# A change to a kernel

A Trainium2 kernel in Tile for eight cores. Each change is traced through the code before it is run; then its result is given, and at the end why.

## The inputs

From the reference program:

~~~python
kernel_name = 'mk_decoder_postln_d1_seqx_r8_4e3a69'
~~~

The reference program's inputs, by name, type and shape, before any split over the cores:

~~~text
x: bfloat16 [64, 128, 128]
ctx_768: bfloat16 [64, 77, 96]
L0_attn_Wq: bfloat16 [128, 128]
L0_attn_bq: bfloat16 [128]
L0_attn_Wk: bfloat16 [128, 128]
L0_attn_bk: bfloat16 [128]
L0_attn_Wv: bfloat16 [128, 128]
L0_attn_bv: bfloat16 [128]
L0_attn_Wo: bfloat16 [128, 128]
L0_attn_bo: bfloat16 [128]
L0_xattn_Wq: bfloat16 [128, 128]
L0_xattn_bq: bfloat16 [128]
L0_xattn_Wk: bfloat16 [96, 128]
L0_xattn_bk: bfloat16 [128]
L0_xattn_Wv: bfloat16 [96, 128]
L0_xattn_bv: bfloat16 [128]
L0_ffn_w_router: bfloat16 [128, 8]
L0_ffn_w_gating: bfloat16 [128, 8]
L0_ffn_w_gate: bfloat16 [8, 128, 512]
L0_ffn_w_up: bfloat16 [8, 128, 512]
L0_ffn_w_down: bfloat16 [8, 512, 128]
~~~

## The kernel

This version passes the check below.

~~~python
from concourse import mybir
import concourse.bass as bass
from concourse.masks import make_identity
BF = mybir.dt.bfloat16
F32 = mybir.dt.float32
ALU = mybir.AluOpType
ACT = mybir.ActivationFunctionType
AX = mybir.AxisListType
ALLC = ("core_a", "core_b", "hbm")
def input_shard_spec():
    return {"x": (ALLC, None, None), "ctx_768": (ALLC, None, None)}
PRIO = {'xt0': 10, 'w12': 11, 'xa0': 12, 'vl0': 13, 'vd0': 14, 'w0': 15, 'k0': 16, 'ql0': 17, 'qa0': 18, 'u0': 19, 'u1': 20, 'xt1': 21, 'xa4': 22, 'vl1': 23, 'xa8': 24, 'vd1': 25, 'k1': 26, 'w34': 27, 'res': 28, 'xp0': 29, 'xv0': 30, 'ql1': 31, 'qa4': 32, 'qa8': 33, 'u2': 34, 'u3': 35, 'u4': 36, 'xp1': 37, 'xv1': 38, 'c1': 39, 'c2': 40, 'c3': 41, 'ffn': 42, 'c0': 5, 'ex': 3}
WINDOWS = [(6, ((1, 1), (2, 0))), (20, ((2, 1), (3, 0))), (32, ((3, 1),))]
BUFS = {"A": 3, "g": 2, "u": 2, "acc": 1}
EARLY = {(0, 0), (0, 1), (1, 0)} | {("unit", i) for i in range(10)}
class Order:
    SLACK = 0.2
    LAT = {"PE": 0.2, "ACT": 0.13, "DVE": 0.13, "POOL": 0.15, "DMA": 0.0, "NONE": 0.0}
    def __init__(self, bufs, arrivals):
        self.bufs, self.tok = bufs, dict(arrivals)
        self.free = {e: 0.0 for e in self.LAT}
        self.ring = {t: [] for t in bufs}
        self.where, self.live, self.gate = {}, [], lambda kind, at: 0.0
        self.warm = False
        self.note = lambda kind: None
    def took(self, tag, tile):
        self.where[id(tile)] = (tag, len(self.ring[tag]), tile)
        self.ring[tag].append(None)
    def add(self, gen, prio, at=0.0):
        st = {"gen": gen, "prio": prio, "ready": at, "end": at, "last": None}
        self.advance(st)
        return st
    def advance(self, st):
        try:
            st["op"] = next(st["gen"])
            if st not in self.live:
                self.live.append(st)
        except StopIteration:
            if st in self.live:
                self.live.remove(st)
    def start(self, st):
        op = st["op"]
        t = max(st["end"] if st["last"] == op["eng"] else st["ready"], self.free[op["eng"]])
        for n in op["need"]:
            if n not in self.tok:
                return None
            t = max(t, self.tok[n])
        want = {}
        for tag in op["alloc"]:
            i = len(self.ring[tag]) + want.get(tag, 0) - self.bufs[tag]
            want[tag] = want.get(tag, 0) + 1
            if i >= 0:
                if self.ring[tag][i] is None:
                    return None
                t = max(t, self.ring[tag][i])
        if op["kind"]:
            d = self.gate(op["kind"], st)
            if d is None:
                return None
        return t
    def go(self):
        while self.live:
            by = {}
            for st in self.live:
                t = self.start(st)
                if t is not None:
                    by.setdefault(st["op"]["eng"], []).append((t, st["prio"], st))
            assert by, [(s["op"]) for s in self.live]
            best = None
            for eng, cand in by.items():
                first = min(c[0] for c in cand)
                pick = min((c for c in cand if c[0] <= first + self.SLACK), key=lambda c: (c[1], c[0]))
                if best is None or first < best[0]:
                    best = (first, pick[2], pick[0])
            _, st, t = best
            op = st["op"]
            dur = op["dur"] * (0.6 if self.warm and op["eng"] == "PE" else 1.0)
            end = t + dur
            if op["eng"] not in ("DMA", "NONE"):
                self.free[op["eng"]] = end
            seen = end + self.LAT[op["eng"]]
            st["ready"] = seen
            st["end"], st["last"] = end, op["eng"]
            for tile in op["free"]:
                tag, i, _ = self.where[id(tile)]
                self.ring[tag][i] = seen
            self.now = seen
            self.advance(st)
            if op["done"]:
                self.tok[op["done"]] = seen
            self.note(op["kind"])
def op(eng, dur, need=(), alloc=(), free=(), done=None, kind=None):
    return dict(eng=eng, dur=dur, need=list(need), alloc=list(alloc), free=free, done=done, kind=kind)
def kernel(tc, ins, outs):
    nc = tc.nc
    V, S, G, T = nc.vector, nc.scalar, nc.gpsimd, nc.tensor
    out = outs[0]
    NB, GB, NG = 8, 2, 4
    PADT = 144
    sc1 = 8 ** -0.5
    sc2 = 128 ** -0.5
    def behind(later, earlier):
        tc.add_manual_dep(later.ins, earlier.ins.name,
                          mybir.DependencyInfo(mybir.DependencyClass.Sync, mybir.DependencyReason.DATA),
                          reason="DMA bandwidth order")
    with (
        tc.sbuf_pool(name="const", bufs=1) as cp,
        tc.sbuf_pool(name="work", bufs=4) as wp,
        tc.sbuf_pool(name="hbuf", bufs=6) as hp,
        tc.psum_pool(name="ps", bufs=1) as pp,
        tc.tile_pool(name="dram", bufs=1, space=bass.MemoryType.DRAM) as dp,
    ):
        order = Order(BUFS, {"x0": 2.9, "x1": 5.0, "w12": 3.2, "w0": 3.8, "w34": 5.5, "ctx": 5.0, "wkvx": 7.5, "bq": 4.0,
                             "bvq": 8.5, "bo": 9.0, "bvx": 9.5, "wr": 10.5})
        def ps(tag, shape, dt=F32):
            t = pp.tile(shape, dt, tag=tag, bufs=BUFS[tag], name=tag)
            order.took(tag, t)
            return t
        x_sb = cp.tile([128, NB, 128], BF, name="x_sb")
        xv = ins["x"][:].rearrange("b t d -> t b d")
        wnat = cp.tile([128, 5, 128], BF, name="wnat")
        cols = cp.tile([128, 3], BF, name="cols")
        ctx_sb = cp.tile([77, NB, 96], BF, name="ctx_sb")
        wkx = cp.tile([96, 128], BF, name="wkx")
        wvx = cp.tile([96, 128], BF, name="wvx")
        bo_bc = cp.tile([128, 128], BF, name="bo_bc")
        bvx_bc = cp.tile([128, 128], BF, name="bvx_bc")
        wr = cp.tile([128, 16], BF, name="wr")
        wg = cp.tile([128, 8, 512], BF, name="wg")
        wu = cp.tile([128, 8, 512], BF, name="wu")
        wd = cp.tile([128, 8, 4, 128], BF, name="wd")
        nc.sync.dma_start(out=x_sb[:, 0:4], in_=xv[:, 0:4])
        nc.scalar.dma_start(out=wnat[:, 2, :], in_=ins["L0_attn_Wv"][:, :])
        nc.sync.dma_start(out=wnat[:, 1, :], in_=ins["L0_attn_Wk"][:, :])
        nc.scalar.dma_start(out=wnat[:, 0, :], in_=ins["L0_attn_Wq"][:, :])
        nc.sync.dma_start(out=x_sb[:, 4:8], in_=xv[:, 4:8])
        nc.scalar.dma_start(out=cols[:, 0:1], in_=ins["L0_attn_bq"][:].unsqueeze(1))
        nc.sync.dma_start(out=ctx_sb[:], in_=ins["ctx_768"][:].rearrange("b t d -> t b d"))
        nc.sync.dma_start(out=wnat[:, 3, :], in_=ins["L0_attn_Wo"][:, :])
        nc.sync.dma_start(out=wnat[:, 4, :], in_=ins["L0_xattn_Wq"][:, :])
        ident = cp.tile([128, 128], BF, name="ident")
        make_identity(nc, ident[:])
        maskh = cp.tile([128, 16], F32, name="maskh")
        G.memset(maskh[:], 1.0)
        G.affine_select(out=maskh[:], in_=maskh[:], compare_op=ALU.is_ge, fill=0.0, base=0,
                        pattern=[[-8, 16]], channel_multiplier=1)
        G.affine_select(out=maskh[:], in_=maskh[:], compare_op=ALU.is_ge, fill=0.0, base=7,
                        pattern=[[8, 16]], channel_multiplier=-1)
        nhalf = cp.tile([128, GB], F32, name="nhalf")
        G.memset(nhalf[:], -0.5)
        perm = cp.tile([128, 3, 3, 16], BF, name="perm")
        V.memset(perm[:, 2], 0.0)
        V.tensor_copy(out=perm[:, 0:2], in_=ident[:, 0:96].rearrange("p (c i d) -> p c d i", c=2, d=3))
        V.tensor_copy(out=perm[:, 2, :, 0:10], in_=ident[:, 96:126].rearrange("p (i d) -> p d i", d=3))
        V.tensor_copy(out=perm[:, 2, 0:2, 10], in_=ident[:, 126:128])
        NSL = (8, 10)
        vl = [cp.tile([128, 16, NSL[q], 9], BF, name=f"vl{q}") for q in range(2)]
        vh = [cp.tile([128, 2, 8, NSL[q] * 9], BF, name=f"vh{q}") for q in range(2)]
        vb = [cp.tile([128, 2, 4, 8, NSL[q] * 9], BF, name=f"vb{q}") for q in range(2)]
        V.memset(vl[0][:, :, :, 8:9], 1.0)
        Kbd = cp.tile([128, 8, NB, PADT], BF, name="Kbd")
        G.memset(Kbd[:, :, 0:4, 128:PADT], 0.0)
        mask8 = cp.tile([128, 8], F32, name="mask8")
        V.tensor_tensor(out=mask8[:], in0=maskh[:, 0:8], in1=maskh[:, 8:16], op=ALU.add)
        mask4 = cp.tile([128, 4], F32, name="mask4")
        V.tensor_reduce(out=mask4[:], in_=mask8[:].rearrange("p (a b) -> p a b", b=2), axis=AX.X, op=ALU.add)
        QeL = cp.tile([128, NB, 4, 2, 16], BF, name="QeL")
        QoL = cp.tile([128, NB, 4, 2, 16], BF, name="QoL")
        QeA = cp.tile([128, 36, 2, 16], BF, name="QeA")
        QoA = cp.tile([128, 36, 2, 16], BF, name="QoA")
        V.memset(QeL[:, :, :, 1, :], 0.0)
        V.memset(QoL[:, :, :, 0, :], 0.0)
        V.memset(QeA[:, :, 1, :], 0.0)
        V.memset(QoA[:, :, 0, :], 0.0)
        NS = 8
        PTe = cp.tile([128, NS, 2, 4, 2, 16], BF, name="PTe")
        PTo = cp.tile([128, NS, 2, 4, 2, 16], BF, name="PTo")
        G.memset(PTe[:, :, :, :, 1, :], 0.0)
        G.memset(PTo[:, :, :, :, 0, :], 0.0)
        G.memset(Kbd[:, :, 4:8, 128:PADT], 0.0)
        G.memset(vl[1][:, :, :, 8:9], 1.0)
        G.memset(vl[1][:, :, 9, 0:8], 0.0)
        nc.gpsimd.dma_start(out=wkx[:], in_=ins["L0_xattn_Wk"][:, :])
        nc.gpsimd.dma_start(out=wvx[:], in_=ins["L0_xattn_Wv"][:, :])
        for i, n in ((1, "L0_attn_bv"), (2, "L0_xattn_bq")):
            nc.gpsimd.dma_start(out=cols[:, i:i + 1], in_=ins[n][:].unsqueeze(1))
        nc.gpsimd.dma_start(out=bo_bc[:], in_=ins["L0_attn_bo"][:].partition_broadcast(128))
        nc.gpsimd.dma_start(out=bvx_bc[:], in_=ins["L0_xattn_bv"][:].partition_broadcast(128))
        nc.gpsimd.dma_start(out=wr[:, 0:8], in_=ins["L0_ffn_w_router"][:, :])
        nc.gpsimd.dma_start(out=wr[:, 8:16], in_=ins["L0_ffn_w_gating"][:, :])
        xT = cp.tile([128, NB, 16, 8], BF, name="xT")
        xA = cp.tile([128, 9, 16, 8], BF, name="xA")
        wT = cp.tile([128, 5, 128], BF, name="wT")
        wqT, wkT, wvT, woT, wqxT = [wT[:, i, :] for i in range(5)]
        pf = perm[:].rearrange("p c d i -> p (c d) i")
        def ck(ap):
            return ap.rearrange("p b k c -> p b c k")
        def xtrans(q):
            yield op("PE", 0.43, need=[f"x{q}"], alloc="A")
            p = ps("A", [128, 4, 8, 16], BF)
            for b in range(4):
                T.transpose(p[:, b].rearrange("p c k -> p (c k)"), x_sb[:, 4 * q + b, :], ident[:])
            yield op("DVE", 0.6, free=[p], done=f"xT{q}")
            V.tensor_copy(out=xT[:, 4 * q:4 * q + 4], in_=p[:].rearrange("p b c k -> p b k c"))
        def xdil(t0, t1, tok, need):
            yield op("PE", 0.15 * (t1 - t0), need=need, alloc="u")
            p = ps("u", [128, 4, 8, 16])
            for t in range(t0, t1):
                j = 0
                while j < 8:
                    b, a = divmod(8 * t + j, 9)
                    w = min(9 - a, 8 - j)
                    T.matmul(p[:, t - t0, j:j + w, :], lhsT=x_sb[:, b, :], rhs=pf[:, a:a + w, :], start=True, stop=True)
                    j += w
            yield op("ACT", 0.05 + 0.11 * (t1 - t0), free=[p], done=tok)
            S.copy(out=xA[:, t0:t1], in_=p[:, 0:t1 - t0].rearrange("p t j i -> p t i j"))
        def wtrans(lst, tok):
            yield op("PE", 0.11 * len(lst), need=[tok], alloc="A")
            p = ps("A", [128, len(lst), 128], BF)
            for j, i in enumerate(lst):
                T.transpose(p[:, j, :], wnat[:, i, :], ident[:])
            yield op("DVE", 0.07 + 0.07 * len(lst), free=[p], done="T" + tok)
            V.tensor_copy(out=wT[:, lst[0]:lst[-1] + 1, :], in_=p[:])
        UNITS = [[("L", 0), ("L", 1), ("A", 0), ("A", 1)], [("A", 2), ("L", 2), ("L", 3), ("A", 3)],
                 [("A", 4), ("L", 4), ("L", 5), ("A", 5)], [("L", 6), ("L", 7), ("A", 6), ("A", 7)], [("A", 8)]]
        OI, SL = {}, {}
        for i, u in enumerate(UNITS):
            for j, tl in enumerate(u):
                OI[tl] = 4 * i + j
        for b in range(8):
            SL[("L", b)] = b % 4
        for t in range(9):
            SL[("A", t)] = 4 + t if t < 4 else t
        def weights(last):
            for e in range(0, 8, 2):
                for d in (
                    nc.sync.dma_start(out=wg[:, e:e + 2], in_=ins["L0_ffn_w_gate"][e:e + 2].rearrange("e h f -> h e f")),
                    nc.sync.dma_start(out=wu[:, e:e + 2], in_=ins["L0_ffn_w_up"][e:e + 2].rearrange("e h f -> h e f")),
                    nc.sync.dma_start(out=wd[:, e:e + 2],
                                      in_=ins["L0_ffn_w_down"][e:e + 2].rearrange("e (c p) h -> p e c h", p=128)),
                ):
                    behind(d, last)
        def vlocal(q):
            yield op("PE", 0.43, need=[f"xT{q}", "Tw12"], alloc="g")
            pv = ps("g", [128, 4, 128])
            for j in range(4):
                T.matmul(pv[:, j, :], lhsT=xT[:, 4 * q + j].rearrange("p k c -> p (k c)"), rhs=wvT, start=True, stop=True)
            yield op("DVE", 0.6, free=[pv], done=f"vl{q}")
            V.tensor_copy(out=vl[q][:, :, 0:4, 0:8], in_=pv[:].rearrange("p t (h d) -> p h t d", h=16))
        def vdil(q):
            for t0, t1 in (((0, 4),) if q == 0 else ((4, 8), (8, 9))):
                yield op("PE", 0.11 * (t1 - t0), need=[f"xA{t0}", "Tw12"], alloc="g")
                pv = ps("g", [128, 4, 128])
                for t in range(t0, t1):
                    T.matmul(pv[:, t - t0, :], lhsT=xA[:, t].rearrange("p k c -> p (k c)"), rhs=wvT, start=True, stop=True)
                s0 = SL[("A", t0)]
                yield op("ACT", 0.05 + 0.11 * (t1 - t0), free=[pv])
                S.copy(out=vl[q][:, :, s0:s0 + t1 - t0, 0:8],
                       in_=pv[:, 0:t1 - t0].rearrange("p t (h d) -> p h t d", h=16))
            yield op("DMA", 6.3, need=[f"vl{q}"])
            dv = dp.tile([16, 16, 8, NSL[q] * 9], BF, name=f"dv{q}")
            nc.sync.dma_start(out=dv[:].rearrange("h k c f -> (k c) h f"),
                              in_=vl[q][:].rearrange("p h s d -> p h (s d)"))
            nc.sync.dma_start(out=vh[q][:].rearrange("p a c f -> p a (c f)"),
                              in_=dv[:].rearrange("(a h) k c f -> (h k) a (c f)", a=2))
            for v in range(4):
                yield op("DVE", 0.43 + 0.07 * q, done=f"vb{q}" if v == 3 else None)
                last = V.tensor_scalar(out=vb[q][:, :, v], in0=vh[q][:], scalar1=mask4[:, v:v + 1], scalar2=None,
                                       op0=ALU.mult)
                if q == 1 and v == 0:
                    weights(last)
        def kproj(q):
            bs = slice(4 * q, 4 * q + 4)
            yield op("PE", 0.43, need=[f"xT{q}", "Tw12"], alloc="A")
            pk = ps("A", [128, 4, 128])
            T.matmul(pk[:].rearrange("p b (c k) -> p b c k", k=16), lhsT=wkT, rhs=ck(xT[:, bs]), start=True, stop=True)
            yield op("ACT", 0.48, free=[pk])
            ksb = wp.tile([128, 4, 128], BF, tag="ksb", name="ksb")
            S.copy(out=ksb[:], in_=pk[:])
            def act():
                for v in range(6, 8):
                    yield op("ACT", 0.61, done=f"ka{q}" if v == 7 else None)
                    S.activation(out=Kbd[:, v, bs, 0:128], in_=ksb[:], func=ACT.Copy, scale=mask8[:, v:v + 1])
            yield op("NONE", 0)
            order.add(act(), PRIO[f"k{q}"], order.now)
            for v in range(6):
                yield op("DVE", 0.263)
                V.tensor_scalar(out=Kbd[:, v, bs, 0:128], in0=ksb[:], scalar1=mask8[:, v:v + 1],
                                scalar2=None, op0=ALU.mult)
            yield op("NONE", 0, need=[f"ka{q}"], done=f"K{q}")
        def qlocal(q):
            bs = slice(4 * q, 4 * q + 4)
            yield op("PE", 0.43, need=[f"xT{q}", "Tw0"], alloc="A")
            pq = ps("A", [128, 16, 2, 16])
            T.matmul(pq[:].rearrange("p (b g) a i -> p b (g a) i", b=4), lhsT=wqT, rhs=ck(xT[:, bs]), start=True, stop=True)
            yield op("DVE", 0.39, need=["bq"])
            V.tensor_scalar(out=QeL[:, bs, :, 0, :].rearrange("p b c i -> p (b c) i"), in0=pq[:, :, 0, :],
                            scalar1=cols[:, 0:1], scalar2=None, op0=ALU.add)
            yield op("ACT", 0.36, free=[pq], done=f"QL{q}")
            S.activation(out=QoL[:, bs, :, 1, :].rearrange("p b c i -> p (b c) i"), in_=pq[:, :, 1, :],
                         func=ACT.Identity, bias=cols[:, 0:1])
        def qdil(t0, t1):
            n = t1 - t0
            yield op("PE", 0.11 * n, need=[f"xA{t0}", "Tw0"], alloc="u")
            pq = ps("u", [128, 16, 2, 16])
            T.matmul(pq[:, 0:4 * n].rearrange("p (b g) a i -> p b (g a) i", b=n), lhsT=wqT, rhs=ck(xA[:, t0:t1]),
                     start=True, stop=True)
            yield op("ACT", 0.12 + 0.06 * n, need=["bq"])
            S.activation(out=QoA[:, 4 * t0:4 * t1, 1, :], in_=pq[:, 0:4 * n, 1, :], func=ACT.Identity, bias=cols[:, 0:1])
            yield op("DVE", 0.12 + 0.067 * n, free=[pq], done=f"QA{t0}")
            V.tensor_scalar(out=QeA[:, 4 * t0:4 * t1, 0, :], in0=pq[:, 0:4 * n, 0, :], scalar1=cols[:, 0:1], scalar2=None,
                            op0=ALU.add)
        osb = cp.tile([128, 20, 16, 8], BF, name="osb")
        def chunk(kind, t, j):
            if kind == "L":
                return t, slice(16 * j, 16 * j + 16)
            b, a = divmod(8 * t + j, 9)
            c, d = divmod(a, 3)
            return b, slice(48 * c + d, 48 * c + d + 46, 3)
        def unit(ui):
            tl = UNITS[ui]
            n = len(tl)
            tag = "gu"[ui % 2]
            q = 0 if ui < 2 else 1
            yield op("PE", 0.34 * n, need=["K0", "QL0", "QA0"] if q == 0 else ["K1", "QL1", "QA4", "QA8"], alloc=tag * 2)
            sp = [ps(tag, [128, 4, 8, 16]) for _ in range(2)]
            for j, (kind, t) in enumerate(tl):
                for cg in range(4):
                    for par in range(2):
                        b0, ts = chunk(kind, t, 2 * cg + par)
                        qq = (QeL, QoL)[par][:, t, cg] if kind == "L" else (QeA, QoA)[par][:, 4 * t + cg]
                        for r in range(2):
                            rs = slice(64 * r, 64 * r + 64)
                            T.matmul(sp[r][32 * cg:32 * cg + 32, j], lhsT=qq[rs].rearrange("p a i -> p (a i)"),
                                     rhs=Kbd[rs, :, b0, ts], start=j == 0 and par == 0, stop=True, skip_group_check=True)
            pe = wp.tile([128, 2, 4, 8, 16], BF, tag="pe", name="pe")
            def half(r):
                yield op("DVE", 0.05 + 0.14 * n)
                mx = wp.tile([128, 4, 8], BF, tag=f"mx{r}", name="mx")
                with nc.allow_low_precision(reason="row max rounded to bf16"):
                    V.tensor_reduce(out=mx[:, 0:n], in_=sp[r][:, 0:n], axis=AX.X, op=ALU.max, negate=True)
                yield op("PE", 0.11 * n)
                T.matmul(sp[r][:, 0:n], lhsT=ident[:], rhs=mx[:, 0:n].unsqueeze(3).to_broadcast([128, n, 8, 16]),
                         start=False, stop=True, skip_group_check=True)
                yield op("ACT", 0.05 + 0.11 * n, free=[sp[r]], done=f"pe{ui}{r}", kind="E")
                S.activation(out=pe[:, r, 0:n], in_=sp[r][:, 0:n], func=ACT.Exp, scale=sc1)
            yield op("NONE", 0)
            for r in range(2):
                order.add(half(r), PRIO[f"u{ui}"], order.now)
            yield op("PE", 0.22 * n, need=[f"pe{ui}0", f"pe{ui}1"] + ([f"val{ui - 2}"] if ui > 1 else []), alloc=["acc"])
            pt = ps("acc", [128, 4, 2, 4, 2, 16], BF)
            for j in range(n):
                for hf in range(2):
                    T.transpose(pt[:, j, hf].rearrange("p c a i -> p (c a i)"),
                                pe[:, hf, j].rearrange("p h k -> p (h k)"), ident[:])
            s0 = 4 * (ui % 2)
            yield op("ACT", 0.05 + 0.11 * n)
            S.copy(out=PTe[:, s0:s0 + n, :, :, 0, :], in_=pt[:, 0:n, :, :, 0, :])
            yield op("DVE", 0.06 + 0.07 * n, free=[pt])
            V.tensor_copy(out=PTo[:, s0:s0 + n, :, :, 1, :], in_=pt[:, 0:n, :, :, 1, :])
            yield op("PE", 0.3 * n, need=[f"vb{q}"], alloc=tag * 2, done=f"val{ui}")
            po = [ps(tag, [128, 8, 4, 9]) for _ in range(2)]
            for j, tk in enumerate(tl):
                v0 = SL[tk] * 9
                for hf in range(2):
                    for cg in range(4):
                        for par in range(2):
                            for r in range(2):
                                rs = slice(64 * r, 64 * r + 64)
                                T.matmul(po[r][32 * cg:32 * cg + 32, 2 * j + hf],
                                         lhsT=(PTe, PTo)[par][rs, s0 + j, hf, cg].rearrange("p a i -> p (a i)"),
                                         rhs=vb[q][rs, hf, :, 2 * cg + par, v0:v0 + 9], start=par == 0, stop=par == 1,
                                         skip_group_check=True)
            ov = osb[:, 4 * ui:4 * ui + 4].rearrange("p j (f r v) d -> p r (j f) v d", f=2, r=2)
            rcs = []
            for r in range(2):
                yield op("DVE", 0.26)
                rc = wp.tile([128, 8, 4], F32, tag=f"rc{r}", name="rc")
                V.reciprocal(out=rc[:, 0:2 * n], in_=po[r][:, 0:2 * n, :, 8])
                rcs.append(rc)
            for r in range(2):
                yield op("DVE", 0.34, free=[po[r]], done=f"o{ui}" if r == 1 else None)
                V.tensor_tensor(out=ov[:, r, 0:2 * n], in0=po[r][:, 0:2 * n, :, 0:8],
                                in1=rcs[r][:, 0:2 * n].unsqueeze(3).to_broadcast([128, 2 * n, 4, 8]), op=ALU.mult)
        ctxT = cp.tile([96, NB, 77], BF, name="ctxT")
        kxT = cp.tile([128, NB, 77], BF, name="kxT")
        Mx = cp.tile([128, NB, 77], BF, name="Mx")
        vx = cp.tile([77, NB, 129], BF, name="vx")
        G.memset(vx[:, :, 128:129], 1.0)
        bqx = cp.tile([128, 128], BF, name="bqx")
        def xpre(q):
            bs = slice(4 * q, 4 * q + 4)
            yield op("PE", 0.3, need=["ctx"], alloc="A")
            p = ps("A", [96, 4, 128], BF)
            for b in range(4):
                T.transpose(p[:, b, 0:77], ctx_sb[:, 4 * q + b, :], ident[0:77, 0:77])
            yield op("ACT", 0.31, free=[p], done=f"ctxT{q}")
            S.copy(out=ctxT[:, bs, :], in_=p[:, :, 0:77])
            yield op("PE", 0.26, need=["wkvx"], alloc="A")
            p = ps("A", [128, 4, 77])
            T.matmul(p[:], lhsT=wkx[:], rhs=ctxT[:, bs, :], start=True, stop=True)
            yield op("ACT", 0.31, free=[p])
            S.copy(out=kxT[:, bs, :], in_=p[:])
            yield op("PE", 0.26, need=["Tw34"], alloc="A")
            p = ps("A", [128, 4, 77])
            T.matmul(p[:], lhsT=wqxT, rhs=kxT[:, bs, :], start=True, stop=True)
            yield op("ACT", 0.31, free=[p], done=f"Mx{q}")
            S.copy(out=Mx[:, bs, :], in_=p[:])
        def xval(q):
            bs = slice(4 * q, 4 * q + 4)
            yield op("PE", 0.43, need=["wkvx", f"ctxT{q}"], alloc="A")
            p = ps("A", [77, 4, 128])
            for b in range(4):
                T.matmul(p[:, b, :], lhsT=ctxT[:, 4 * q + b, :], rhs=wvx[:], start=True, stop=True)
            yield op("ACT", 0.48, free=[p], done=f"vx{q}")
            S.copy(out=vx[:, bs, 0:128], in_=p[:])
        xb = cp.tile([128, NB, 128], BF, name="xb")
        def residual():
            yield op("DVE", 0.14, need=["bvq"])
            bv2 = cp.tile([128, 128], BF, name="bv2")
            V.tensor_scalar(out=bv2[:], in0=cols[:, 1:2].to_broadcast([128, 128]), scalar1=2.0, scalar2=None, op0=ALU.mult)
            yield op("PE", 0.11, need=["Tw34"], alloc="A")
            pb = ps("A", [128, 128])
            T.matmul(pb[:], lhsT=bv2[:], rhs=woT, start=True, stop=True)
            yield op("DVE", 0.2, need=["bo"], free=[pb])
            bof = cp.tile([128, 128], BF, name="bof")
            V.tensor_tensor(out=bof[:], in0=pb[:], in1=bo_bc[:], op=ALU.add)
            for h in range(2):
                yield op("POOL", 1.1, done=f"xb{h}")
                hs = slice(4 * h, 4 * h + 4)
                G.tensor_tensor(out=xb[:, hs], in0=x_sb[:, hs], in1=bof[:].unsqueeze(1).to_broadcast([128, 4, 128]),
                                op=ALU.add)
            yield op("DVE", 0.14, done="bqx")
            V.tensor_copy(out=bqx[:], in_=cols[:, 2:3].to_broadcast([128, 128]))
        def normalise(r, dst, tg, need=(), free=(), done=None):
            st = wp.tile([128, GB, 6], F32, tag=tg + "st", name="st")
            mv = wp.tile([128, GB, 2], F32, tag=tg + "mv", name="mv")
            rs = wp.tile([128, GB], F32, tag=tg + "rs", name="rs")
            ve = wp.tile([128, GB], F32, tag=tg + "ve", name="ve")
            yield op("DVE", 0.75, need=need)
            for b in range(GB):
                V.bn_stats(out=st[:, b, :], in_=r[:, b, :])
            for b in range(GB):
                V.bn_aggr(out=mv[:, b, :], in_=st[:, b, :])
            V.tensor_scalar(out=ve[:], in0=mv[:, :, 1], scalar1=1e-5, scalar2=None, op0=ALU.add)
            yield op("POOL", 0.66)
            G.tensor_tensor(out=rs[:], in0=ve[:], in1=nhalf[:], op=ALU.pow)
            yield op("DVE", 0.6, free=free, done=done)
            for b in range(GB):
                V.tensor_scalar(out=dst[:, b, :], in0=r[:, b, :], scalar1=mv[:, b, 0:1], scalar2=rs[:, b:b + 1],
                                op0=ALU.subtract, op1=ALU.mult)
        x2Ts, xes = {}, {}
        def chain(g):
            bs = slice(g * GB, (g + 1) * GB)
            q = g // 2
            yield op("PE", 0.9, need=[["o0", "o1"], ["o1", "o2"], ["o2", "o3"], ["o3", "o4"]][g], alloc="A")
            po = ps("A", [128, GB, 128])
            for bl in range(GB):
                T.matmul(po[:, bl, :], lhsT=osb[:, OI[("L", g * GB + bl)]].rearrange("p h d -> p (h d)"),
                         rhs=ident[:], start=bl == 0, stop=True, skip_group_check=True)
            for n in range(18 * g, 18 * g + 18):
                b, a = divmod(n, 9)
                c, d = divmod(a, 3)
                t, j = divmod(n, 8)
                nq = 16 if c < 2 else (11 if d < 2 else 10)
                st = 48 * c + d
                T.matmul(po[:, b - g * GB, st:st + 3 * (nq - 1) + 1:3],
                         lhsT=osb[:, OI[("A", t)]].rearrange("p h d -> p (h d)"),
                         rhs=ident[:, 16 * j:16 * j + nq], start=False, stop=True, skip_group_check=True)
            yield op("ACT", 0.27, free=[po])
            oT = wp.tile([128, GB, 128], BF, tag="oT", name="oT")
            S.copy(out=oT[:], in_=po[:])
            yield op("PE", 0.43, need=["Tw34", f"xb{q}"], alloc="A")
            py = ps("A", [128, GB, 128])
            T.matmul(py[:], lhsT=ident[:], rhs=xb[:, bs, :], start=True, stop=False, skip_group_check=True)
            for b in range(GB):
                T.matmul(py[:, b, :], lhsT=oT[:, b, :], rhs=woT, start=False, stop=True, skip_group_check=True)
            x1 = wp.tile([128, GB, 128], BF, tag="x1", name="x1")
            yield from normalise(py, x1, "", free=[py])
            def bias():
                yield op("POOL", 0.63, need=["bvx"], done=f"x1b{g}")
                G.tensor_tensor(out=x1b[:], in0=x1[:], in1=bvx_bc[:].unsqueeze(1).to_broadcast([128, GB, 128]), op=ALU.add)
            x1b = wp.tile([128, GB, 128], BF, tag="x1b", name="x1b")
            yield op("NONE", 0)
            order.add(bias(), PRIO[f"c{g}"], order.now)
            yield op("PE", 0.22, alloc="A")
            p = ps("A", [128, GB, 128], BF)
            for b in range(GB):
                T.transpose(p[:, b, :], x1[:, b, :], ident[:])
            yield op("ACT", 0.27, free=[p])
            x1T = wp.tile([128, GB, 128], BF, tag="x1T", name="x1T")
            S.copy(out=x1T[:], in_=p[:])
            yield op("PE", 0.28, need=["bqx", f"Mx{q}"], alloc="A")
            s2 = ps("A", [128, GB, 77])
            T.matmul(s2[:], lhsT=bqx[:], rhs=kxT[:, bs, :], start=True, stop=False, skip_group_check=True)
            for b in range(GB):
                T.matmul(s2[:, b, :], lhsT=x1T[:, b, :], rhs=Mx[:, g * GB + b, :], start=False, stop=True, skip_group_check=True)
            yield op("DVE", 0.5, free=[s2])
            m2 = wp.tile([128, GB], F32, tag="m2", name="m2")
            V.tensor_reduce(out=m2[:], in_=s2[:], axis=AX.X, op=ALU.max)
            s2m = wp.tile([128, GB, 77], F32, tag="s2m", name="s2m")
            V.tensor_tensor(out=s2m[:], in0=s2[:], in1=m2[:].unsqueeze(2).to_broadcast([128, GB, 77]), op=ALU.subtract)
            yield op("ACT", 0.18, kind=("E", g, 0))
            p2e = wp.tile([128, GB, 77], BF, tag="p2e", name="p2e")
            S.activation(out=p2e[:], in_=s2m[:], func=ACT.Exp, scale=sc2)
            yield op("PE", 0.22, alloc="A")
            p = ps("A", [77, GB, 128], BF)
            for b in range(GB):
                T.transpose(p[:, b, :], p2e[:, b, :], ident[:])
            yield op("ACT", 0.27, free=[p])
            p2T = wp.tile([77, GB, 128], BF, tag="p2T", name="p2T")
            S.copy(out=p2T[:], in_=p[:])
            yield op("PE", 0.22, need=[f"vx{q}"], alloc="A")
            po2 = ps("A", [128, GB, 129])
            for b in range(GB):
                T.matmul(po2[:, b, :], lhsT=p2T[:, b, :], rhs=vx[:, g * GB + b, :], start=True, stop=True)
            yield op("DVE", 0.75, need=[f"x1b{g}"], free=[po2])
            rc2 = wp.tile([128, GB], F32, tag="rc2", name="rc2")
            V.reciprocal(out=rc2[:], in_=po2[:, :, 128])
            r2 = wp.tile([128, GB, 128], F32, tag="r", name="r2")
            for b in range(GB):
                V.scalar_tensor_tensor(out=r2[:, b, :], in0=po2[:, b, 0:128], scalar=rc2[:, b:b + 1], in1=x1b[:, b, :],
                                       op0=ALU.mult, op1=ALU.add)
            x2 = wp.tile([128, GB, 128], BF, tag="x2", name="x2")
            yield from normalise(r2, x2, "")
            yield op("PE", 0.22, alloc="A")
            p = ps("A", [128, GB, 128], BF)
            for b in range(GB):
                T.transpose(p[:, b, :], x2[:, b, :], ident[:])
            yield op("ACT", 0.27, free=[p], done=f"x2T{g}")
            x2T = wp.tile([128, GB, 128], BF, tag="x2T", name="x2T")
            S.copy(out=x2T[:], in_=p[:])
            x2f = x2Ts[g] = x2T[:].rearrange("p b t -> p (b t)")
            yield op("PE", 0.1, need=["wr"], alloc="A")
            pr = ps("A", [128, GB, 2, 8])
            for b in range(GB):
                T.matmul(pr[:, b].rearrange("p a e -> p (a e)"), lhsT=x2T[:, b, :], rhs=wr[:], start=True, stop=True)
            yield op("DVE", 0.33, free=[pr])
            mr = wp.tile([128, GB, 2], F32, tag="mr", name="mr")
            V.tensor_reduce(out=mr[:], in_=pr[:], axis=AX.X, op=ALU.max)
            lr = wp.tile([128, GB, 2, 8], F32, tag="lr", name="lr")
            V.tensor_tensor(out=lr[:], in0=pr[:], in1=mr[:].unsqueeze(3).to_broadcast([128, GB, 2, 8]), op=ALU.subtract)
            yield op("ACT", 0.22, kind=("E", g, 1))
            er = wp.tile([128, 3, GB, 8], F32, tag="er", name="er")
            S.activation(out=er[:, 0], in_=lr[:, :, 0, :], func=ACT.Exp)
            S.activation(out=er[:, 1], in_=lr[:, :, 1, :], func=ACT.Exp, scale=10.0)
            yield op("DVE", 1.15)
            V.tensor_tensor(out=er[:, 2], in0=er[:, 0], in1=er[:, 1], op=ALU.mult)
            sr = wp.tile([128, 3, GB], F32, tag="sr", name="sr")
            V.tensor_reduce(out=sr[:], in_=er[:], axis=AX.X, op=ALU.add)
            t1 = wp.tile([128, GB], F32, tag="t1", name="t1")
            V.tensor_tensor(out=t1[:], in0=sr[:, 0], in1=sr[:, 1], op=ALU.mult)
            V.scalar_tensor_tensor(out=t1[:], in0=t1[:], scalar=1e-9, in1=sr[:, 2], op0=ALU.mult, op1=ALU.add)
            V.reciprocal(out=t1[:], in_=t1[:])
            xe = xes[g] = wp.tile([128, 8, GB * 128], BF, tag="xe", name="xe", bufs=3)
            if g == 0:
                cwf = wp.tile([128, GB, 8], F32, tag="cwf", name="cwf", bufs=1)
                cwo = cwf[:]
            else:
                cw = wp.tile([128, 8, GB], BF, tag="cw", name="cw")
                cwo = cw[:].rearrange("p e b -> p b e")
            V.tensor_tensor(out=cwo, in0=er[:, 2], in1=t1[:].unsqueeze(2).to_broadcast([128, GB, 8]), op=ALU.mult)
            if g == 0:
                dg = wp.tile([128, 8, GB, 128], BF, tag="dg", name="dg", bufs=1)
                for e in range(0, 8, 2):
                    yield op("DVE", 0.65)
                    for ee in (e, e + 1):
                        for b in range(GB):
                            V.tensor_scalar(out=dg[:, ee, b, :], in0=ident[:], scalar1=cwf[:, b, ee:ee + 1], scalar2=None,
                                            op0=ALU.mult)
                    yield op("PE", 0.43, alloc="A")
                    p = ps("A", [128, 2, GB * 128])
                    for ee in (e, e + 1):
                        for b in range(GB):
                            T.matmul(p[:, ee - e, 128 * b:128 * b + 128], lhsT=x2[:, b, :], rhs=dg[:, ee, b, :],
                                     start=True, stop=True)
                    yield op("ACT", 0.48, free=[p], done=f"xe{g}{e}")
                    S.copy(out=xe[:, e:e + 2, :], in_=p[:])
            else:
                yield op("PE", 0.1, alloc="A")
                pc = ps("A", [16, 128], BF)
                T.transpose(pc[:], cw[:].rearrange("p e b -> p (e b)"), ident[:])
                yield op("DVE", 0.13, free=[pc])
                cwT = wp.tile([16, 128], BF, tag="cwT", name="cwT")
                V.tensor_copy(out=cwT[:], in_=pc[:])
                yield op("DMA", 4.8)
                dcw = dp.tile([16, 128], BF, name=f"dcw{g}")
                nc.sync.dma_start(out=dcw[:], in_=cwT[:])
                cwb = wp.tile([128, 8, GB * 128], BF, tag="cwb", name="cwb", bufs=1)
                nc.sync.dma_start(out=cwb[:].rearrange("p e t -> p (e t)"),
                                  in_=dcw[:].rearrange("r t -> (r t)").partition_broadcast(128))
                for e in range(8):
                    yield op("POOL", 0.63, done=f"xe{g}{e - 1}" if e % 2 else None)
                    G.tensor_tensor(out=xe[:, e, :], in0=x2f, in1=cwb[:, e, :], op=ALU.mult)
        xout = cp.tile([128, NB, 128], BF, name="xout")
        every = [cp.tile([128, 8, GB, 128], BF, name=f"every{g}") for g in range(2)]
        accs = {}
        silus = [0]
        def finish(g):
            yield op("ACT", 0.27, free=[accs[g]])
            r3 = wp.tile([128, GB, 128], F32, tag="r3", name="r3", bufs=2)
            S.copy(out=r3[:], in_=accs[g][:])
            bs = slice(g * GB, (g + 1) * GB)
            yield from normalise(r3, xout[:, bs, :], "f")
            ov = out[:].rearrange("(r g b) t d -> g r (b t d)", r=8, g=NG)[g].rearrange("r (p f) -> p r f", p=128)
            ev = every[g % 2]
            with tc.collective(replica_groups=[list(range(8))], shared_outs=[ev[:]], sems=1) as cc:
                (recv,) = cc.sems
                cc.remote_dma_broadcast_einops(
                    ev[:].rearrange("p r b d -> p r (b d)"), xout[:, bs, :].rearrange("p b d -> p (b d)"),
                    remote_sem=recv, repeat="R p f -> S p R f")
                cc.wait_inc(recv, 16, acquire=[ev[:]])
            nc.sync.dma_start(out=ov, in_=ev[:].rearrange("p r b d -> p r (b d)"))
        def expert(k, pg, pu):
            g, e, c2 = k // 16, (k % 16) // 2, k % 2
            yield op("ACT", 0.48, free=[pg], kind="S")
            silus[0] += 1
            sg = hp.tile([128, 2, 256], BF, tag="sg", name="sg")
            S.activation(out=sg[:], in_=pg[:], func=ACT.Silu)
            yield op("DVE", 0.6, need=[f"u{k}"], free=pu)
            hT = hp.tile([128, 2, GB, 128], BF, tag="hT", name="hT")
            V.tensor_tensor(out=hT[:].rearrange("p k b t -> p k (b t)"), in0=pu[0][:], in1=sg[:], op=ALU.mult)
            yield op("PE", 0.42, need=[f"d{k - 1}"] if k else [], alloc=["acc"] if k % 16 == 0 else [], done=f"d{k}")
            if k % 16 == 0:
                accs[g] = ps("acc", [128, GB, 128])
                for b in range(GB):
                    T.matmul(accs[g][:, b, :], lhsT=x2Ts[g][:, b::GB], rhs=ident[:], start=b == 0, stop=True,
                             skip_group_check=True)
            hv = hT[:].rearrange("p k b t -> p k (b t)")
            for kk in range(2):
                for b in range(GB):
                    T.matmul(accs[g][:, b, :], lhsT=hv[:, kk, b::GB], rhs=wd[:, e, 2 * c2 + kk, :], start=False,
                             stop=True, skip_group_check=True)
            if k % 16 == 15:
                yield from finish(g)
        def ffn():
            for k in range(16 * NG):
                g, e, c2 = k // 16, (k % 16) // 2, k % 2
                fs = [slice(128 * (2 * c2 + kk), 128 * (2 * c2 + kk) + 128) for kk in range(2)]
                yield op("PE", 0.44, need=[f"x2T{g}"] + (["pre"] if k == 0 else []), alloc="g")
                order.warm = True
                pg = ps("g", [128, 2, 256])
                for kk in range(2):
                    T.matmul(pg[:, kk, :], lhsT=wg[:, e, fs[kk]], rhs=x2Ts[g], start=True, stop=True)
                pus = []
                order.add(expert(k, pg, pus), PRIO["ex"], order.now)
                yield op("PE", 0.44, need=[f"xe{g}{e - e % 2}"], alloc="u", done=f"u{k}")
                pu = ps("u", [128, 2, 256])
                pus.append(pu)
                for kk in range(2):
                    T.matmul(pu[:, kk, :], lhsT=wu[:, e, fs[kk]], rhs=xes[g][:, e, :], start=True, stop=True)
        emitted = set()
        def gate(kind, st):
            if kind == "S":
                return 0.0 if EARLY <= emitted else None
            if kind == "E":
                return 0.0
            me = kind[1:]
            if me in EARLY:
                return 0.0
            for at, members in WINDOWS:
                if me in members:
                    if silus[0] < at:
                        return None
                    here = {s["op"]["kind"][1:] for s in order.live if isinstance(s["op"]["kind"], tuple)}
                    return 0.0 if all(m in here or m in emitted for m in members) else None
            return None
        def note(kind):
            if isinstance(kind, tuple):
                emitted.add(kind[1:])
            elif kind == "E":
                emitted.add(("unit", sum(1 for m in emitted if m[0] == "unit")))
            if "pre" not in order.tok and EARLY <= emitted:
                order.tok["pre"] = 0.0
        order.gate, order.note = gate, note
        ET = mybir.EngineType
        with tc.manual_schedule(engines={ET.PE, ET.Activation, ET.DVE}):
            for name, gen in (
                ("xt0", xtrans(0)), ("w12", wtrans([1, 2], "w12")), ("xa0", xdil(0, 4, "xA0", ["x0"])), ("vl0", vlocal(0)),
                ("vd0", vdil(0)), ("w0", wtrans([0], "w0")), ("k0", kproj(0)), ("ql0", qlocal(0)), ("qa0", qdil(0, 4)),
                ("u0", unit(0)), ("xt1", xtrans(1)), ("xa4", xdil(4, 8, "xA4", ["x0", "x1"])), ("vl1", vlocal(1)),
                ("xa8", xdil(8, 9, "xA8", ["x1"])), ("vd1", vdil(1)), ("u1", unit(1)), ("k1", kproj(1)),
                ("w34", wtrans([3, 4], "w34")), ("res", residual()), ("xp0", xpre(0)), ("xv0", xval(0)), ("ql1", qlocal(1)),
                ("qa4", qdil(4, 8)), ("qa8", qdil(8, 9)), ("u2", unit(2)), ("u3", unit(3)), ("u4", unit(4)), ("xp1", xpre(1)),
                ("xv1", xval(1)), ("c0", chain(0)), ("c1", chain(1)), ("c2", chain(2)), ("c3", chain(3)), ("ffn", ffn()),
            ):
                order.add(gen, PRIO[name])
            order.go()
~~~

## The check

Each version is built for the chip and then run in the instruction-level simulator with its race detector on. The run must end, and the outputs must be finite and agree with the reference within bounds. A version can fail by a data race, a semaphore race, a deadlock, NaN or inf, wrong values, a read of memory that it has not written, or a refusal by the build. The simulator fills memory that was never written with NaN and refuses most reads of bytes that still belong to an earlier tile. Tile gives a tile its slot at its first write; tiles of one tag take their slots in the order in which the code first writes them, while other ready work may be reordered; a deadlock over slots is found when the kernel is built.

## Change 1, to the kernel above

~~~diff
--- before.py
+++ after.py
@@ -9,19 +9,19 @@
 ALLC = ("core_a", "core_b", "hbm")
 def input_shard_spec():
     return {"x": (ALLC, None, None), "ctx_768": (ALLC, None, None)}
-PRIO = {'xt0': 10, 'w12': 11, 'xa0': 12, 'vl0': 13, 'vd0': 14, 'w0': 15, 'k0': 16, 'ql0': 17, 'qa0': 18, 'u0': 19, 'u1': 20, 'xt1': 21, 'xa4': 22, 'vl1': 23, 'xa8': 24, 'vd1': 25, 'k1': 26, 'w34': 27, 'res': 28, 'xp0': 29, 'xv0': 30, 'ql1': 31, 'qa4': 32, 'qa8': 33, 'u2': 34, 'u3': 35, 'u4': 36, 'xp1': 37, 'xv1': 38, 'c1': 39, 'c2': 40, 'c3': 41, 'ffn': 42, 'c0': 5, 'ex': 3}
-WINDOWS = [(6, ((1, 1), (2, 0))), (20, ((2, 1), (3, 0))), (32, ((3, 1),))]
+PRIO = {'vl1': 0, 'xp1': 1, 'xa4': 2, 'c1': 3, 'qa0': 4, 'u0': 5, 'c2': 6, 'c0': 7, 'vd0': 8, 'k0': 9, 'u2': 10, 'w12': 11, 'ql0': 12, 'qa4': 13, 'u1': 14, 'xt0': 15, 'k1': 16, 'u4': 17, 'c3': 18, 'ffn': 19, 'xa8': 20, 'xv0': 21, 'qa8': 22, 'vd1': 23, 'xa0': 24, 'w0': 25, 'xv1': 26, 'u3': 27, 'w34': 28, 'xt1': 29, 'ql1': 30, 'xp0': 31, 'vl0': 32, 'res': 33, 'ex': 34}
+WINDOWS = [(8, ((3, 1),)), (26, ((3, 0), (2, 1)))]
 BUFS = {"A": 3, "g": 2, "u": 2, "acc": 1}
-EARLY = {(0, 0), (0, 1), (1, 0)} | {("unit", i) for i in range(10)}
+EARLY = {(0, 0), (0, 1), (1, 0), (1, 1), (2, 0)} | {("unit", i) for i in range(10)}
 class Order:
-    SLACK = 0.2
+    SLACK = 0.05
     LAT = {"PE": 0.2, "ACT": 0.13, "DVE": 0.13, "POOL": 0.15, "DMA": 0.0, "NONE": 0.0}
     def __init__(self, bufs, arrivals):
         self.bufs, self.tok = bufs, dict(arrivals)
         self.free = {e: 0.0 for e in self.LAT}
         self.ring = {t: [] for t in bufs}
         self.where, self.live, self.gate = {}, [], lambda kind, at: 0.0
-        self.warm = False
+        self.warm = self.silu = False
         self.note = lambda kind: None
     def took(self, tag, tile):
         self.where[id(tile)] = (tag, len(self.ring[tag]), tile)
@@ -75,6 +75,9 @@
             _, st, t = best
             op = st["op"]
             dur = op["dur"] * (0.6 if self.warm and op["eng"] == "PE" else 1.0)
+            if op["kind"] and (op["kind"] == "S") != self.silu:
+                self.silu = not self.silu
+                dur += 1.28
             end = t + dur
             if op["eng"] not in ("DMA", "NONE"):
                 self.free[op["eng"]] = end
@@ -322,7 +325,7 @@
             n = len(tl)
             tag = "gu"[ui % 2]
             q = 0 if ui < 2 else 1
-            yield op("PE", 0.34 * n, need=["K0", "QL0", "QA0"] if q == 0 else ["K1", "QL1", "QA4", "QA8"], alloc=tag * 2)
+            yield op("PE", 0.2 * n, need=["K0", "QL0", "QA0"] if q == 0 else ["K1", "QL1", "QA4", "QA8"], alloc=tag * 2)
             sp = [ps(tag, [128, 4, 8, 16]) for _ in range(2)]
             for j, (kind, t) in enumerate(tl):
                 for cg in range(4):
@@ -358,7 +361,7 @@
             S.copy(out=PTe[:, s0:s0 + n, :, :, 0, :], in_=pt[:, 0:n, :, :, 0, :])
             yield op("DVE", 0.06 + 0.07 * n, free=[pt])
             V.tensor_copy(out=PTo[:, s0:s0 + n, :, :, 1, :], in_=pt[:, 0:n, :, :, 1, :])
-            yield op("PE", 0.3 * n, need=[f"vb{q}"], alloc=tag * 2, done=f"val{ui}")
+            yield op("PE", 0.26 * n, need=[f"vb{q}"], alloc=tag * 2, done=f"val{ui}")
             po = [ps(tag, [128, 8, 4, 9]) for _ in range(2)]
             for j, tk in enumerate(tl):
                 v0 = SL[tk] * 9
@@ -652,6 +655,8 @@
         emitted = set()
         def gate(kind, st):
             if kind == "S":
+                if any(0 < len(emitted.intersection(m)) < len(m) for _, m in WINDOWS):
+                    return None
                 return 0.0 if EARLY <= emitted else None
             if kind == "E":
                 return 0.0
~~~

### Trace

1. The hunks in order.
- `PRIO`: every priority but that of `w12` is renumbered. `'ex'` goes from 3 to 34 (last) and `'ffn'` from 42 to 19. This sets emission order only.
- `WINDOWS`: (3,1) is now at 8 silus, and (3,0) with (2,1) at 26.
- `EARLY` gains (1,1) and (2,0).
- `SLACK` goes from 0.2 to 0.05.
- A new flag `silu` adds 1.28 to a modelled duration when the kind switches.
- Unit matmul durations become 0.2n and 0.26n (model numbers).
- `gate` for "S" refuses while a window is partly emitted.
- No shape, tag, bank, semaphore or operand changes.

2. Emission order is program order, so each read must follow its writer through `need`.
- `chain(1)` needs `o1`, `o2`. It covers L2, L3 and A2 to A4, which lie in units 1 and 2. `chain(3)` covers L6, L7 and A6 to A8, in units 3 and 4.
- `unit(2)` reads A4, with n = 32..39 and so b = 3 and 4, yet lists only `K1`. Could `K1` come before `K0`? x0 arrives at 2.9 and x1 at 5.0, and `k0` (9) outranks `k1` (16), so K0 is emitted first.

3. Are the FFN weights traced before they are read? `weights(last)` is called inside `vdil(1)`. `ffn` needs `pre`, which now contains (2,0). That exp follows `need` `o2`, `o3`, hence `vb1`, hence the weights. Closed more tightly than before.

4. Can the windows stall?
- (3,1) asks for 8 silus but follows (3,0), which asks for 26.
- Silus reach 26 inside group 1, whose `xe1` depends only on (1,1), now in `EARLY`.
- (2,1) and (3,0) each test `m in here or m in emitted`. When one is emitted, S is blocked, and the other is live with its gate open.
- Chain 3 needs `o4`, so unit 4 needs `acc` and two "g" slots. At worst `ffn` stops at k=32 on `xe20`. Its pg is freed by a silu that needs no pu, and `acc` is freed by `finish(1)`. Unit 4 then runs.

The model's own `assert by` is not reached here.

5. Slots that the model tracks are A, g, u and acc. It does not track `wp` (4) or `hp` (6).
- `pe` has five tiles. Unit 4's first write needs an earlier unit's transposes, and those of units 0 and 1 need only `acc`, so they come early.
- `xe` has three slots. xe3 is first written after 26 silus, and by then all reads of xe0 (k ≤ 15) are emitted.
- `cwb` has one slot, with DMA writes and Pool reads. Neither engine is in the manual list, and no cycle appears.

6. `hT` in `hp` is another, with six slots. It is written on DVE by `V.tensor_tensor(out=hT...)` and read by the down matmuls, op `d{k}` on PE. Before, `ex` = 3 let a ready down matmul beat `ffn`. Now `ffn` wins every tie, and nothing in `start` limits how many hT are outstanding. How far can the down matmuls fall behind?

7. Run of the model from the first pg at t = 0, without chain work. Warm PE: pg 0.264, pu 0.264, down 0.252. ACT takes 0.48 and DVE 0.6. Call the DVE product H and the down matmul D.
- Taking the first pg as warm too, the first silu ends at 2.224 because of the switch. H0 runs 2.354–2.954, seen at 3.084.
- At 3.084 D0 and pu2 tie, and pu2 goes. At 3.348 pg3 ties and goes. At 3.612 pu3 must await H1 (3.684), beyond slack 0.05, so D0 runs between pg3 and pu3.
- pg4 and pu4 win ties at 4.128 and 4.392. D1 runs at 4.920, between pg5 and pu5.
- D2 runs at 5.700 (pg6) and D3 at 6.480 (pg7). pu8 wins at 7.260. D4 runs at 7.788 (pg9) and D5 at 8.568 (pg10).

8. The lag of D(d), placed after pg(d+L), is L = 3, 4, 4, 4, 5, 5. Three down matmuls go out for every four k, so L grows by one per three D: 6 near d=7, 7 near d=10, 8 near d=13 and 9 near d=16. Every 16 k, `alloc=["acc"]` holds the next D until the `finish` copy (about 0.2 + ACT wait + 0.27 + 0.13), which adds roughly one more.

9. What lag is fatal? H(d+6) needs the slot of hT(d), which D(d) releases. pu(d+8) needs the slot of pu(d+6), released by H(d+6), because "u" has two. PE, ACT and DVE keep their emitted order under `manual_schedule`.
- With L = 8, D(d) stands ahead of pu(d+8) and the pair resolves.
- With L = 9, pu(d+8) is ahead of D(d) on PE: pu(d+8) waits for H(d+6), H(d+6) for D(d), and D(d) for pu(d+8). That is a cycle. `manual_schedule` fixes the emitted order on PE, ACT and DVE, so no engine steps around it.

10. What lets the backlog drain? Chain work on DVE delays H and thus pu, giving D room. The exp window at 26 silus stalls S by about 2.6 plus the exps. `ffn` stalls at k=32 on `xe20`. These may keep the first half below 9. From k=32 on, chain 2 is done with its exps, xe2 pairs come from Pool every 1.26 while four k take about 2.9, and xe3 follows. So k = 32..63 runs nearly unbroken, apart from the `normalise` of `finish` on DVE (0.75 and 0.6). From L = 3, sixteen D give L near 9 at d = 48, where the `acc` handover adds more and pu56 to pu63 still exist. The margin is about one.

11. `sg` also has six slots. Silu k is held by pg(k), and pu by a two-slot ring, so at most three are live. No data is exposed by order alone, since Tile orders real accesses, and the collectives keep the order g = 0..3 through `d{k}`.

12. Weighing: values, races and uninitialised reads close through `need` and Tile's dependencies. The one open fault is the six-slot hT ring against the lowest-priority down matmuls. The hand-run model drives it to a cycle with the two-slot "u" ring. The estimate leaves out contention, so it is likely rather than certain. The forecast is a slot deadlock, found when the kernel is built.

Verdict before the run: it deadlocks (chance of passing: 30 in 100).

### Result

The version deadlocked.

~~~text
concourse.bass_interp.DeadlockException: Deadlock detected!
Tile hT_2065 (needed by I-2066, InstTensorTensor from kernel.py::625) is waiting for a slot of tag 'hT' (without tag= or offset=, a tile's tag is its name) of pool 'hbuf' (bufs=6); all of that tag's slots are held by hT_1990, hT_1999, hT_2013, hT_2026, hT_2042, hT_2051.
Tile u_2081 (needed by I-2082, InstMatmult from kernel.py::654) is waiting for a slot of tag 'u' (without tag= or offset=, a tile's tag is its name) of pool 'ps' (bufs=2); all of that tag's slots are held by u_2055, u_2069.
If the tiles on a line above must be live at the same time, raise bufs= for their tag or give some of them another tag.
Core 0, ins I-2083, InstMatmult from kernel.py::654 deadlocked waiting for instruction I-2082, InstMatmult from kernel.py::654 to start in instruction I-2083
Core 0, ins I-2085, InstTensorTensor from kernel.py::625 deadlocked waiting for instruction I-2066, InstTensorTensor from kernel.py::625 to start in instruction I-2085
Core 0, ins I-2089, InstMatmult from kernel.py::647 deadlocked waiting for instruction I-2083, InstMatmult from kernel.py::654 to start in instruction I-2089
Core 0, ins I-2090, InstMatmult from kernel.py::647 deadlocked waiting for instruction I-2089, InstMatmult from kernel.py::647 to start in instruction I-2090
Core 0, ins I-2092, InstMatmult from kernel.py::630 deadlocked waiting for instruction I-2090, InstMatmult from kernel.py::647 to start in instruction I-2092
Core 0, ins I-2093, InstMatmult from kernel.py::630 deadlocked waiting for instruction I-2092, InstMatmult from kernel.py::630 to start in instruction I-2093
Core 0, ins I-2094, InstMatmult from kernel.py::635 deadlocked waiting for instruction I-2093, InstMatmult from kernel.py::630 to start in instruction I-2094
Core 0, ins I-2094, InstMatmult from kernel.py::635 deadlocked waiting for instruction I-2092, InstMatmult from kernel.py::630 to start in instruction I-2094
[cut]
~~~

## Trying a fix

Steps 8 and 9 found it: `hT_2065` (I-2066) lacks a slot, `u_2081` (I-2082) stands behind it, and I-2092, opening a group at line 630, stands behind I-2090. The model must count six `hT`: the product is held for `d{k-6}`, which keeps the new priorities.

~~~diff
--- before.py
+++ after.py
@@ -621,5 +621,5 @@
             sg = hp.tile([128, 2, 256], BF, tag="sg", name="sg")
             S.activation(out=sg[:], in_=pg[:], func=ACT.Silu)
-            yield op("DVE", 0.6, need=[f"u{k}"], free=pu)
+            yield op("DVE", 0.6, need=[f"u{k}"] + ([f"d{k - 6}"] if k > 5 else []), free=pu)
             hT = hp.tile([128, 2, GB, 128], BF, tag="hT", name="hT")
             V.tensor_tensor(out=hT[:].rearrange("p k b t -> p k (b t)"), in0=pu[0][:], in1=sg[:], op=ALU.mult)
~~~

Product k is now emitted only after down matmul k-6, so at most six `hT` are unread in program order. While it is held, the two-slot "u" ring keeps the second later pu out, and PE falls to the down matmul. That one needs only its own product and `acc`, which `finish` or unit 4 frees, so the model should not stall. The emission order shifts, so a fault hidden behind the deadlock remains a small risk. Chance of passing: 86 in 100.

The patched version passed the check.

The pass confirms that holding product k for `d{k - 6}` removes the cycle. The patch cures the fault, adding no order beyond the six slots, and gives up only `ffn`'s longer lead. "needs only its own product and `acc`" is false: that op also needs `d{k - 1}`. That `u_2081` waits on I-2066 was inferred, not printed. The literal 6 must follow `bufs=6`; `sg` stays uncounted. The patched version was not run on a chip.

## Why change 1 failed

Under `manual_schedule`, a slot's releasing instruction must not stand, in the fixed order of its own engine, behind an instruction that waits for that slot, directly or through other instructions. The rule comes from the code and the message. Emitting the release before the instruction that needs the slot is enough to avoid this. It is not always necessary when the two are on different engines: at step 9's L = 8 the down matmul may be emitted after the product that needs its slot, and the pair still resolves. `Order` emits the release first for the tags A, g, u and acc alone, so `hT` rested on priorities. Before the change, `'ex': 3` let a ready down matmul go ahead of `ffn` at 42, which kept the backlog short.

On a chip. The build stops while the instructions are being ordered, so no program exists and nothing reaches a chip.

The trace in hindsight. The forecast was right. Steps 6 and 9 decided it: six hT slots, the two-slot u ring and fixed PE order. Step 10 placed the cycle late, near d = 48. The message prints `kernel.py::630`, the `x2Ts` matmul at `k % 16 == 0`, so the stall sits at a group boundary. Which boundary is not printed. If the six held hT are d to d+5, as is likely, the gate pair ahead of the group-opening matmul belongs to d+9, the L = 9 that step 9 calls fatal. Step 8's growth rates were an estimate that omitted chain work. Step 4's claim that the windows do not stall fits both runs: emission got far enough for Tile to report slots, and the patched version, with its windows unchanged, passed. That pass also bears out, for its own emission order, step 5 on the `xe` and `cwb` slots and step 11 on `sg`, none of which was given a new limit.

To carry over. When a change reorders emission under a manual schedule, list every pool tag the ordering model does not count and check that no slot's releasing instruction stands on its fixed-order engine behind an instruction that waits for that slot, directly or through others. Emitting each release before the instruction that needs the slot is a simple way to ensure it.
